# A change to a kernel

A Trainium2 kernel in raw Bass. Each change is traced through the code before it is run; then its result is given, and at the end why.

## The inputs

From the reference program:

~~~python
kernel_name = 'mk_prb_d1_jaxref_r8_2b4651'
_drawn_inputs = setup_inputs
def setup_inputs(seed: int=0):
    np.random.seed(seed)
    _w = jnp.asarray
    def _L0_attn_setup():
        import jax, jax.numpy as jnp
        import numpy as np
        B, N, D, H = (4, 512, 128, 16)
        HD = D // H
        def _kernel(x):
            return jax.nn.elu(x) + 1.0
        key = jax.random.key(seed)
        k1, k2, k3, k4 = jax.random.split(key, 4)
        x = jax.random.normal(k1, (B, N, D), dtype=jnp.float32)
        w_qkv = jax.random.normal(k2, (3 * D, D), dtype=jnp.float32) * (1.0 / np.sqrt(D))
        w_out = jax.random.normal(k3, (D, D), dtype=jnp.float32) * (1.0 / np.sqrt(D))
        b_out = jax.random.normal(k4, (D,), dtype=jnp.float32) * 0.01
        return {'x': x, 'w_qkv': w_qkv, 'w_out': w_out, 'b_out': b_out}
    _L0_attn_in = _L0_attn_setup()
    def _L0_ffn_setup():
        import jax, jax.numpy as jnp
        import numpy as np
        TOP_K = 2
        key = jax.random.key(seed)
        ks = jax.random.split(key, 5)
        B, S, H, I, E = (4, 256, 128, 512, 8)
        scale_hi = (2.0 / (H + I)) ** 0.5
        scale_he = (2.0 / (H + E)) ** 0.5
        return {'x': jax.random.normal(ks[0], (B, S, H), dtype=jnp.float32), 'router_w': jax.random.normal(ks[1], (E, H), dtype=jnp.float32) * scale_he, 'gate_w': jax.random.normal(ks[2], (E, I, H), dtype=jnp.float32) * scale_hi, 'up_w': jax.random.normal(ks[3], (E, I, H), dtype=jnp.float32) * scale_hi, 'down_w': jax.random.normal(ks[4], (E, H, I), dtype=jnp.float32) * scale_hi}
    _L0_ffn_in = _L0_ffn_setup()
    _d = {'L0_attn_x': _L0_attn_in['x'], 'L0_attn_w_qkv': _L0_attn_in['w_qkv'], 'L0_attn_w_out': _L0_attn_in['w_out'], 'L0_attn_b_out': _L0_attn_in['b_out'], 'L0_ffn_router_w': _L0_ffn_in['router_w'], 'L0_ffn_gate_w': _L0_ffn_in['gate_w'], 'L0_ffn_up_w': _L0_ffn_in['up_w'], 'L0_ffn_down_w': _L0_ffn_in['down_w']}
    _x0 = _d['L0_attn_x']
    _d['L0_attn_x'] = jax.random.normal(jax.random.fold_in(jax.random.key(seed), 1), (4, 512, 128), dtype=_x0.dtype)
    del _x0
    return _d
def setup_inputs(seed=0):
    import zlib
    import numpy as np
    out = dict(_drawn_inputs(seed))
    spreads = {}
    factors = {'L0_attn_b_out': 5.642}
    for name, (base, spread) in spreads.items():
        noise = np.random.default_rng([zlib.crc32(name.encode()), seed]).standard_normal(out[name].shape)
        drawn = base * np.exp(spread * noise) if base else spread * noise
        out[name] = jnp.asarray(drawn.astype(out[name].dtype))
    for name, factor in factors.items():
        out[name] = (out[name] * factor).astype(out[name].dtype)
    return out
~~~

## The kernel

This version passes the check below. Parts that the changes do not touch are left out, as marked.

~~~python
from contextlib import ExitStack
import numpy as np
import concourse.bass as bass
from concourse import mybir
F32 = mybir.dt.float32
F16 = mybir.dt.float16
I32 = mybir.dt.int32
U32 = mybir.dt.uint32
ALU = mybir.AluOpType
ACT = mybir.ActivationFunctionType
AX_X = mybir.AxisListType.X
P = 128
D = 128
NBATCH, SEQ = 4, 512
T = NBATCH * SEQ
NT = T // P
TPB = SEQ // P
H, HD = 16, 8
E, I = 8, 512
IC = I // P
TOP = 2
NS = (TOP * T + E * (P - 1)) // P
RING = 3
NR = NS // RING
NWORD = RING + 2
assert NR * RING == NS
NW = D + H
LN_EPS, Z_EPS = 1e-5, 1e-6
TAKEN = 1e30
NO_ROW = 2 * TOP * T
_SIZES = dict(ident=P, upper=P, ones=P, prefix=P, total=E, rev=E, tiles=NS, lanes=P, steps=NT,
              below=E * E, code=TOP * NT, heads=D, headsel=H)
COL, _at = {}, 0
for _name, _n in _SIZES.items():
    COL[_name] = (_at, _at + _n)
    _at += _n
NCONST = _at
WARM = 4
def constants():
    c = np.zeros((P, NCONST), np.float32)
    p = np.arange(P)
    def put(name, value):
        c[:, COL[name][0]:COL[name][1]] = value
    put("ident", np.eye(P))
# ... lines 45 to 50 left out
    put("tiles", np.arange(NS))
# ... lines 52 to 54 left out
    token = P * np.arange(NT)[None, :] + p[:, None] + 1
    put("code", np.concatenate([-token, token], 1))
    put("heads", (p[:, None] // HD) == (p[None, :] // HD))
    put("headsel", (p[:, None] // HD) == np.arange(H))
    return c
def moe_attention_block(nc, x, wqkv, wout, bout, router, gate, up, down, const, out):
    with ExitStack() as ctx:
        def sb(name, shape, dt=F32):
            return ctx.enter_context(nc.sbuf_tensor(name, shape, dt))
        def sem(name):
            return ctx.enter_context(nc.semaphore(name))
        bank = [ctx.enter_context(nc.psum_tensor(f"bank{n}", [P, 512], F32)) for n in range(8)]
        xn_rows = nc.dram_tensor("xn_rows", (T, D), F32, kind="Internal").ap()
        expert_rows = nc.dram_tensor("expert_rows", (TOP * T, D), F32, kind="Internal").ap()
        X = sb("X", [P, NT, D])
        XN = sb("XN", [P, NT, D])
        XNT = sb("XNT", [P, T])
        Wqkv = sb("Wqkv", [P, 3 * D])
# ... lines 73 to 78 left out
        K = sb("K", [P, NCONST])
# ... lines 80 to 90 left out
        PK = sb("PK", [P, NBATCH, SEQ])
        PQ = sb("PQ", [P, NBATCH, SEQ])
        V1 = sb("V1", [P, NT, D + 1])
        KVR = sb("KVR", [P, NBATCH, NW])
        den = sb("den", [P, 2, H])
        z = sb("z", [P, 2, H])
        O = sb("O", [P, NT, D])
        OT = sb("OT", [P, 2, SEQ])
        XB = sb("XB", [P, NT, D])
        top = sb("top", [P, TOP, NT])
        L2 = sb("L2", [P, NT, E])
        Ls = sb("Ls", [P, NT, E])
        Ex = sb("Ex", [P, NT, E])
# ... lines 104 to 108 left out
        OH = sb("OH", [P, TOP, NT, E])
        M16 = sb("M16", [P, NT * E], F16)
        psum2 = sb("psum2", [P, NT])
        WT = sb("WT", [P, TOP, NT, E])
# ... lines 113 to 122 left out
        base = sb("base", [P, E])
# ... lines 124 to 133 left out
        code = sb("code_of_slot", [P, NS])
        row1 = sb("row1", [P, NS])
        second = sb("second", [P, NS])
        pad = sb("pad", [P, NS])
        IDX = sb("IDX", [P, NS, 2], U32)
        ge = sb("ge", [P, NS, E])
        eid = sb("eid", [P, NS + 2])
        words = sb("words", [P, NR])
        word = sb("word", [P, NR], I32)
# ... lines 143 to 147 left out
        XG = sb("XG", [P, RING, D])
        XGT = sb("XGT", [P, RING, P])
        SG = sb("SG", [P, I])
        HG = sb("HG", [P, I])
        HT = sb("HT", [P, I])
        Y = sb("Y", [P, RING, D])
        Y01 = sb("Y01", [P, TOP, NT, D])
        def k_(name, n=None):
            a, b = COL[name]
            return K[:, a:b]
        def over_tiles(ap, n=NT):
            return ap.unsqueeze(1).to_broadcast([P, n, E])
        def over_experts(ap, n=NT):
            return ap.unsqueeze(2).to_broadcast([P, n, E])
# ... lines 162 to 173 left out
        xt_copied = sem("xt_copied")
        consts16 = sem("consts16")
        logits_made = sem("logits_made")
        shifted = sem("shifted")
        exp_ready = sem("exp_ready")
# ... lines 179 to 186 left out
        code_made = sem("code_made")
        index_ready = sem("index_ready")
        word_ready = sem("word_ready")
        mean_step = sem("mean_step")
        den_ready = sem("den_ready")
        k_made = sem("k_made")
        v_made = sem("v_made")
        q_made = sem("q_made")
        k_taken = sem("k_taken")
# ... lines 196 to 198 left out
        v_taken = sem("v_taken")
        q_taken = sem("q_taken")
        phik_ready = sem("phik_ready")
        phiq_ready = sem("phiq_ready")
        v_ones = sem("v_ones")
        kv_made = sem("kv_made")
        kv_ready = sem("kv_ready")
        num_made = sem("num_made")
        o_ready = sem("o_ready")
        ot_made = sem("ot_made")
        ot_copied = sem("ot_copied")
        proj_made = sem("proj_made")
        proj_added = sem("proj_added")
        xb_ready = sem("xb_ready")
# ... lines 213 to 233 left out
        out_d = out.rearrange("(q c p) d -> q p c d", p=P, c=TPB)
        def quarter(buf, q):
            return buf[:, q * TPB:(q + 1) * TPB, :]
        block = ctx.enter_context(nc.Block())
        @block.sync
        def _(sp):
            for q in range(0, NBATCH, 2):
                sp.dma_start(quarter(X, q), x_d[q]).then_inc(x_loaded[q], 16)
            sp.dma_start(Wr[:], router).then_inc(attn_weights_loaded, 16)
            sp.dma_start(Wqkv[:], wqkv).then_inc(attn_weights_loaded, 16)
            sp.dma_start(Wout[:], wout).then_inc(attn_weights_loaded, 16)
            sp.dma_start(Bout[:], bout.partition_broadcast(P)).then_inc(attn_weights_loaded, 16)
            sp.dma_start(Wg[:], gate).then_inc(gate_loaded, 16)
            sp.dma_start(Wu[:], up).then_inc(up_loaded, 16)
            sp.dma_start(Wd[:], down).then_inc(down_loaded, 16)
            for r in range(RING):
                sp.wait_ge(scattered[r], 16 * NR)
            for q in range(NBATCH):
                sp.dma_start(quarter(Y01[:, 0], q), er_d[0, q]).then_inc(first_loaded[q], 16)
            for q in range(NBATCH):
                sp.wait_ge(final_ready, q + 1)
                sp.dma_start(out_d[q], quarter(X, q)).then_inc(out_stored, 16)
            sp.wait_ge(out_stored, 16 * NBATCH)
        @block.scalar
        def _(act):
            for q in range(1, NBATCH, 2):
                act.dma_start(quarter(X, q), x_d[q]).then_inc(x_loaded[q], 16)
            act.dma_start(K[:], const).then_inc(const_loaded, 16)
            act.wait_ge(var_ready, 1)
            nc.scalar.activation(std[:], var[:], ACT.Sqrt).then_inc(std_ready, 1)
            for q in range(NBATCH):
                act.wait_ge(xt_made, q + 1)
                nc.scalar.copy(XNT[:, q * SEQ:(q + 1) * SEQ], bank[q % 2][:]).then_inc(xt_copied, 1)
                act.wait_ge(xn_ready, (q + 1) * TPB)
                act.dma_start(xn_d[q], quarter(XN, q)).then_inc(xn_stored, 16)
            act.wait_ge(shifted, 1)
            nc.scalar.activation(Ex[:], Ls[:], ACT.Exp).then_inc(exp_ready, 1)
            taken = [0]
            def phi_terms(source, ez, rz, done, done_value, b):
                if b >= 2:
                    act.wait_ge(done_value, b - 1)
                nc.scalar.activation(ez[:, b % 2], source, ACT.Relu, scale=-1.0).then_inc(negative, 1)
                taken[0] += 1
                nc.scalar.activation(rz[:, b % 2], source, ACT.Relu).then_inc(done[0], 1)
                act.wait_ge(negative, taken[0])
                nc.scalar.activation(ez[:, b % 2], ez[:, b % 2], ACT.Exp, scale=-1.0).then_inc(done[1], 1)
            for b in range(NBATCH):
                act.wait_ge(k_made, b + 1)
                phi_terms(bank[0][:], ek, rk, (k_taken, k_terms), phik_ready, b)
                act.wait_ge(v_made, b + 1)
                nc.scalar.copy(V1[:, b * TPB:(b + 1) * TPB, 0:D],
                               bank[1][:].rearrange("p (c d) -> p c d", d=D)).then_inc(v_taken, 1)
                act.wait_ge(q_made, b + 1)
                phi_terms(bank[2][:], eq, rq, (q_taken, q_terms), phiq_ready, b)
            nc.scalar.preload_act_table(ACT.Silu)
            for b in range(NBATCH):
                act.wait_ge(ot_made, b + 1)
                if b >= 2:
                    act.wait_ge(proj_made, b - 1)
                nc.scalar.copy(OT[:, b % 2], bank[2][:]).then_inc(ot_copied, 1)
            def activate(s, first=False):
                act.wait_ge(gate_made, s + 1)
                if not first:
                    act.wait_ge(hidden_ready, s)
                nc.scalar.activation(SG[:], bank[0][:], ACT.Silu).then_inc(silu_ready, 1)
                act.wait_ge(ht_made, s + 1)
                if not first:
                    act.wait_ge(y_made, s)
                nc.scalar.copy(HT[:], bank[2][:]).then_inc(ht_copied, 1)
            activate(0, first=True)
            with act.Fori(1, NS) as s:
                activate(s)
            for q in range(NBATCH):
                if q == 0:
                    for r in range(RING):
                        act.wait_ge(scattered[r], 16 * NR)
                act.dma_start(quarter(Y01[:, 1], q), er_d[1, q]).then_inc(second_loaded[q], 16)
        @block.gpsimd
        def _(pool):
            nc.gpsimd.memset(V1[:, :, D:D + 1], 1.0).then_inc(v_ones, 1)
            pool.wait_ge(const_loaded, 16)
            nc.gpsimd.tensor_copy(upper16[:], k_("upper"))
            nc.gpsimd.tensor_copy(ones16[:], k_("ones"))
            nc.gpsimd.tensor_copy(prefix16[:], k_("prefix"))
            nc.gpsimd.tensor_copy(total16[:], k_("total")).then_inc(consts16, 1)
            pool.wait_ge(consts16, 1)
            for q in range(NBATCH):
                pool.wait_ge(x_loaded[q], 16)
            pool.wait_ge(attn_weights_loaded, 64)
            nc.gpsimd.tensor_tensor(XB[:], X[:], Bout[:].unsqueeze(1).to_broadcast([P, NT, D]),
                                    ALU.add).then_inc(xb_ready, 1)
            def phi(b):
                for terms, ez, rz, to, done in ((k_terms, ek, rk, PK, phik_ready),
                                                (q_terms, eq, rq, PQ, phiq_ready)):
                    pool.wait_ge(terms, b + 1)
                    nc.gpsimd.tensor_tensor(to[:, b], ez[:, b % 2], rz[:, b % 2], ALU.add).then_inc(done, 1)
            for b in range(NBATCH):
                phi(b)
            pool.wait_ge(index_ready, 1)
            pool.wait_ge(xn_stored, 16 * NBATCH)
            def gather(r, tile):
                nc.gpsimd.tensor_copy(gidx[:, r], IDX[:, tile, 0:1]).then_inc(indices_copied, 1)
                pool.wait_ge(indices_copied, 1)
                nc.gpsimd.indirect_dma_start(
                    XG[:, r], None, xn_rows, bass.IndirectOffsetOnAxis(gidx[:, r], 0)).then_inc(gathered[r], 16)
                pool.sem_clear(indices_copied)
            def scatter(r, tile):
                nc.gpsimd.tensor_copy(sidx[:, r], IDX[:, tile, 1:2]).then_inc(indices_copied, 1)
                pool.wait_ge(indices_copied, 1)
                nc.gpsimd.indirect_dma_start(
                    expert_rows, bass.IndirectOffsetOnAxis(sidx[:, r], 0), Y[:, r], None,
                    bounds_check=TOP * T - 1, oob_is_err=False).then_inc(scattered[r], 16)
                pool.sem_clear(indices_copied)
            for r in range(RING):
                gather(r, slice(r, r + 1))
            with pool.Fori(0, NR - 1) as i:
                for r in range(RING):
                    s = i * RING + r
                    pool.wait_ge(xgt_made, s + 1)
                    gather(r, bass.ds(s + RING, 1))
                    pool.wait_ge(y_ready, s + 1)
                    scatter(r, bass.ds(s, 1))
            for r in range(RING):
                s = NS - RING + r
                pool.wait_ge(y_ready, s + 1)
                scatter(r, slice(s, s + 1))
            for r in range(RING):
                pool.wait_ge(scattered[r], 16 * NR)
        @block.vector
        def _(dve):
            steps = [0]
            def step(ins):
                steps[0] += 1
                ins.then_inc(dve_step, 1)
                dve.wait_ge(dve_step, steps[0])
# ... lines 369 to 388 left out
            v.tensor_copy(tiles16[:], k_("tiles").unsqueeze(2).to_broadcast([P, NS, TOP * NT]))
            v.tensor_copy(code16[:], k_("code"))
            v.tensor_copy(lanes16[:], k_("lanes").unsqueeze(2).to_broadcast(
                [P, P, TOP * NT])).then_inc(tables_ready, 1)
            dve.wait_ge(logits_made, NBATCH)
            L = bank[3][:, 0:NT * E].rearrange("p (t e) -> p t e", e=E)
            step(v.tensor_reduce(top[:, 0], L, AX_X, ALU.max))
            def choose(k, logits):
                step(v.tensor_tensor(cand[:], logits, over_experts(top[:, k]), ALU.is_ge))
                step(v.tensor_tensor(cand[:], cand[:], over_tiles(k_("rev")), ALU.mult))
                step(v.tensor_reduce(mark[:], cand[:], AX_X, ALU.max))
                step(v.tensor_tensor(OH[:, k], over_tiles(k_("rev")), over_experts(mark[:]), ALU.is_equal))
# ... lines 401 to 404 left out
            v.tensor_tensor(M16[:].rearrange("p (t e) -> p t e", e=E), OH[:, 0], OH[:, 1],
                            ALU.add).then_inc(chosen, 1)
            v.tensor_tensor(Ls[:], L, over_experts(top[:, 0]), ALU.subtract).then_inc(shifted, 1)
            dve.wait_ge(tot_made, 1)
            v.tensor_copy(tot16[:], bank[7][:, 256:384]).then_inc(tot_copied, 1)
            dve.wait_ge(exp_ready, 1)
            step(v.tensor_reduce(ssum[:], Ex[:], AX_X, ALU.add))
            step(v.reciprocal(rsum[:], ssum[:]))
# ... lines 413 to 416 left out
            step(v.reciprocal(psum2[:], psum2[:]))
            v.tensor_tensor(WTs[:], WTs[:], over_experts(psum2[:]), ALU.mult).then_inc(weights_ready, 1)
            dve.wait_ge(rank_made, 1)
            v.tensor_copy(cnt[:], bank[4][:, P:P + E])
            step(v.tensor_tensor(gt[:], bank[4][:, P:P + E].unsqueeze(2).to_broadcast([P, E, NT]),
# ... lines 422 to 434 left out
            step(v.tensor_copy(hilo16[:], hilo[:]))
            dve.wait_ge(tables_ready, 1)
            step(v.tensor_tensor(OHcode[:], tiles16[:], hilo16[:, 0:1].to_broadcast([P, NS, TOP * NT]),
                                 ALU.is_equal))
            v.tensor_tensor(OHcode[:], OHcode[:], code16[:].unsqueeze(1).to_broadcast([P, NS, TOP * NT]),
                            ALU.mult)
            v.tensor_tensor(OHlo[:], lanes16[:], hilo16[:, 1:2].to_broadcast([P, P, TOP * NT]),
                            ALU.is_equal).then_inc(onehot_ready, 1)
            dve.wait_ge(code_made, 1)
            step(v.tensor_copy(code[:], bank[3][:, P:P + NS]))
            step(v.scalar_tensor_tensor(row1[:], code[:], -1.0, code[:], ALU.mult, ALU.max))
            v.tensor_scalar(IDX[:, :, 0], row1[:], -1.0, 0.0, ALU.add, ALU.max)
            v.tensor_scalar(second[:], code[:], 0.0, float(T), ALU.is_gt, ALU.mult)
            step(v.tensor_scalar(pad[:], code[:], 0.0, float(NO_ROW), ALU.is_equal, ALU.mult))
            step(v.scalar_tensor_tensor(row1[:], row1[:], -1.0, second[:], ALU.add, ALU.add))
            v.tensor_tensor(IDX[:, :, 1], row1[:], pad[:], ALU.add).then_inc(index_ready, 1)
            step(v.tensor_tensor(ge[:], k_("tiles").unsqueeze(2).to_broadcast([P, NS, E]),
                                 over_tiles(base[:], NS), ALU.is_ge))
            step(v.memset(eid[:], 0.0))
            step(v.tensor_reduce(eid[:, 1:NS + 1], ge[:], AX_X, ALU.add))
            step(v.tensor_scalar(eid[:, 1:NS + 1], eid[:, 1:NS + 1], -1.0, None, ALU.add))
            def nth(m):
                return eid[:, m:m + (NR - 1) * RING + 1:RING]
            step(v.tensor_copy(words[:], nth(NWORD - 1)))
            for m in range(NWORD - 2, -1, -1):
                step(v.scalar_tensor_tensor(words[:], words[:], float(E), nth(m), ALU.mult, ALU.add))
            v.tensor_copy(word[:], words[:]).then_inc(word_ready, 1)
            def mean_weight(j):
                if j == 0:
                    dve.wait_ge(sumw_made, 1)
                    v.tensor_reduce(sumw[:], bank[7][:, 0:NT * E].rearrange("p (t e) -> p e t", e=E),
                                    AX_X, ALU.add).then_inc(mean_step, 1)
                    return
                dve.wait_ge(mean_step, j)
                if j == 1:
                    ins = v.tensor_scalar(cnt[:], cnt[:], 1.0, None, ALU.max)
                elif j == 2:
                    ins = v.reciprocal(cnt[:], cnt[:])
                elif j == 3:
                    ins = v.tensor_tensor(meanw[:], sumw[:], cnt[:], ALU.mult)
                elif j == 4:
                    ins = v.tensor_scalar(eid[:, 1:NS + 1], eid[:, 1:NS + 1], -1.0, float(E), ALU.mult, ALU.add)
                elif j == 5:
                    ins = v.tensor_tensor(ge[:], over_tiles(k_("rev"), NS), over_experts(eid[:, 1:NS + 1], NS),
                                          ALU.is_equal)
                elif j == 6:
                    ins = v.tensor_tensor(ge[:], ge[:], over_tiles(meanw[:], NS), ALU.mult)
                else:
                    ins = v.tensor_reduce(scale[:], ge[:], AX_X, ALU.add)
                ins.then_inc(mean_step, 1)
            mean_weight(0)
            for b in range(NBATCH):
                dve.wait_ge(kv_made, NBATCH)
                kv = bank[5][:, b * (D + 1):(b + 1) * (D + 1)] if b < 3 else bank[6][:, 0:D + 1]
                v.tensor_tensor(KVR[:, b, 0:D], kv[:, 0:D], k_("heads"), ALU.mult)
                v.tensor_tensor(KVR[:, b, D:NW], kv[:, D:D + 1].to_broadcast([P, H]), k_("headsel"),
                                ALU.mult).then_inc(kv_ready, 1)
            def add_projection(b):
                if b == 0:
                    dve.wait_ge(xb_ready, 1)
                dve.wait_ge(proj_made, b + 1)
                v.tensor_tensor(quarter(X, b), quarter(XB, b),
                                bank[b % 2][:].rearrange("p (c d) -> p c d", d=D),
                                ALU.add).then_inc(proj_added, 1)
            for j in range(NT // 2):
                dve.wait_ge(num_made, j + 1)
                nd = bank[6 + j % 2][:, 0:2 * NW].rearrange("p (c n) -> p c n", n=NW)
                v.tensor_scalar(den[:], nd[:, :, D:NW], Z_EPS, None, ALU.add).then_inc(den_ready, 1)
                if j:
                    mean_weight(j)
                dve.wait_ge(den_ready, j + 1)
                step(v.reciprocal(z[:], den[:]))
                v.tensor_tensor(O[:, 2 * j:2 * j + 2].rearrange("p c (h d) -> p c h d", d=HD),
                                nd[:, :, 0:D].rearrange("p c (h d) -> p c h d", d=HD),
                                z[:].unsqueeze(3).to_broadcast([P, 2, H, HD]),
                                ALU.mult).then_inc(o_ready, 1)
                if j % 2 == 1 and j >= 3:
                    add_projection(j // 2 - 1)
            add_projection(NBATCH - 1)
            def rows_copied(n, s):
                dve.wait_ge(xgt_made, s + 1)
                v.tensor_copy(XGT[:, n], bank[3][:, 0:P]).then_inc(xgt_copied, 1)
            def hidden(s, first=False):
                dve.wait_ge(silu_ready, s + 1)
                dve.wait_ge(up_made, s + 1)
                if not first:
                    dve.wait_ge(ht_made, s)
                v.tensor_tensor(HG[:], SG[:], bank[1][:], ALU.mult).then_inc(hidden_ready, 1)
            def result(r, s, turn, tile):
                dve.wait_ge(y_made, s + 1)
                if turn is not None:
                    dve.wait_ge(scattered[r], turn * 16)
                v.tensor_scalar(Y[:, r], bank[4][:, 0:D], scale[:, tile], None,
                                ALU.mult).then_inc(y_ready, 1)
            def turn(i, first=False, last=False):
                for r in range(RING):
                    s = i * RING + r
                    if not last or r + 2 < RING:
                        rows_copied((r + 2) % RING, s + 2)
                    if not last or r + 1 < RING:
                        hidden(s + 1)
                    result(r, s, None if first else i,
                           slice(s, s + 1) if first or last else bass.ds(s, 1))
            rows_copied(0, 0)
            rows_copied(1, 1)
            dve.wait_ge(mean_step, NT // 2)
            hidden(0, first=True)
            turn(0, first=True)
# ... lines 543 to 545 left out
            for q in range(NBATCH):
                dve.wait_ge(first_loaded[q], 16)
                v.tensor_tensor(quarter(X, q), quarter(X, q), quarter(Y01[:, 0], q),
                                ALU.add).then_inc(final_step, 1)
                dve.wait_ge(final_step, q + 1)
                dve.wait_ge(second_loaded[q], 16)
                v.tensor_tensor(quarter(X, q), quarter(X, q), quarter(Y01[:, 1], q),
                                ALU.add).then_inc(final_ready, 1)
        @block.tensor
        def _(pe):
# ... lines 556 to 560 left out
            def turn_in(q):
                if q >= 2:
                    pe.wait_ge(xt_copied, q - 1)
                for c in range(TPB):
                    t = q * TPB + c
                    pe.wait_ge(xn_ready, t + 1)
                    last = tp(bank[q % 2][:, c * P:(c + 1) * P], XN[:, t], ident)
                last.then_inc(xt_made, 1)
            def logits(q):
                pe.wait_ge(attn_weights_loaded, 64)
                pe.wait_ge(xt_copied, q + 1)
                for t in range(q * TPB, (q + 1) * TPB):
                    last = mm(bank[3][:, t * E:(t + 1) * E], XNT[:, t * P:(t + 1) * P], Wr[:],
                              start=True, stop=True)
                last.then_inc(logits_made, 1)
            turn_in(0)
            for q in range(1, NBATCH):
                turn_in(q)
                logits(q - 1)
            logits(NBATCH - 1)
            def kv_sum(b):
                pe.wait_ge(phik_ready, b + 1)
                pe.wait_ge(v_taken, b + 1)
                o = bank[5][:, b * (D + 1):(b + 1) * (D + 1)] if b < 3 else bank[6][:, 0:D + 1]
                for c in range(TPB):
                    last = mm(o, PK[:, b, c * P:(c + 1) * P], V1[:, b * TPB + c],
                              start=(c == 0), stop=(c == TPB - 1))
                last.then_inc(kv_made, 1)
            def project_in(b):
                for n, taken, made in ((1, k_taken, k_made), (2, v_taken, v_made)):
                    if b:
                        pe.wait_ge(taken, b)
                    for c in range(TPB):
                        t = b * TPB + c
                        last = mm(bank[n - 1][:, c * P:(c + 1) * P], XNT[:, t * P:(t + 1) * P],
                                  Wqkv[:, n * D:(n + 1) * D], start=True, stop=True)
                    last.then_inc(made, 1)
                if b:
                    pe.wait_ge(q_taken, b)
                mm(bank[2][:], Wqkv[:, 0:D], XNT[:, b * SEQ:(b + 1) * SEQ],
                   start=True, stop=True).then_inc(q_made, 1)
            project_in(0)
            pe.wait_ge(chosen, 1)
            pe.wait_ge(consts16, 1)
            mm(bank[7][:, 256:384], M16[:], ones16[:], start=True, stop=True).then_inc(tot_made, 1)
            mm(bank[4][:, 0:P], upper16[:], M16[:], start=True, stop=False)
            pe.wait_ge(tot_copied, 1)
            mm(bank[4][:, 0:P], tot16[:], prefix16[:], start=False, stop=True)
            mm(bank[4][:, P:P + E], tot16[:], total16[:], start=True, stop=True).then_inc(rank_made, 1)
            project_in(1)
            kv_sum(0)
            project_in(2)
            pe.wait_ge(weights_ready, 1)
            mm(bank[7][:, 0:NT * E], k_("ones"), WTs[:].rearrange("p t e -> p (t e)"),
               start=True, stop=True).then_inc(sumw_made, 1)
            kv_sum(1)
            pe.wait_ge(onehot_ready, 1)
            for c in range(TOP * NT):
                last = mm(bank[3][:, P:P + NS], OHlo[:, :, c], OHcode[:, :, c],
                          start=(c == 0), stop=(c == TOP * NT - 1))
            last.then_inc(code_made, 1)
            project_in(3)
            kv_sum(2)
            kv_sum(3)
            def numerators(j):
                if j == 0:
                    pe.wait_ge(kv_ready, NBATCH)
                if j >= 2:
                    pe.wait_ge(o_ready, j - 1)
                for c in range(2):
                    t = 2 * j + c
                    b = t // TPB
                    last = mm(bank[6 + j % 2][:, c * NW:(c + 1) * NW],
                              PQ[:, b, (t % TPB) * P:(t % TPB + 1) * P], KVR[:, b],
                              start=True, stop=True)
                last.then_inc(num_made, 1)
            def turn_out(b):
                pe.wait_ge(o_ready, 2 * b + 2)
                if b:
                    pe.wait_ge(ot_copied, b)
                for c in range(TPB):
                    last = tp(bank[2][:, c * P:(c + 1) * P], O[:, b * TPB + c], ident)
                last.then_inc(ot_made, 1)
            def project_out(b):
                pe.wait_ge(ot_copied, b + 1)
                if b >= 2:
                    pe.wait_ge(proj_added, b - 1)
                for c in range(TPB):
                    last = mm(bank[b % 2][:, c * P:(c + 1) * P], OT[:, b % 2, c * P:(c + 1) * P],
                              Wout[:], start=True, stop=True)
                last.then_inc(proj_made, 1)
            pe.wait_ge(phiq_ready, NBATCH)
            numerators(0)
            numerators(1)
            for b in range(NBATCH):
                if b + 1 < NBATCH:
                    numerators(2 * b + 2)
                turn_out(b)
                if b + 1 < NBATCH:
                    numerators(2 * b + 3)
                project_out(b)
            def rows_turned(r, s, turn, first=False):
                pe.wait_ge(gathered[r], turn * 16 + 16)
                if not first:
                    pe.wait_ge(xgt_copied, s)
                tp(bank[3][:, 0:P], XG[:, r], ident).then_inc(xgt_made, 1)
            def gate_up(made, taken, n, weights, r, s, e, first=False):
                pe.wait_ge(xgt_copied, s + 1)
                if not first:
                    pe.wait_ge(taken, s)
                mm(bank[n][:], XGT[:, r], weights[:, bass.ds(e * I, I)],
                   start=True, stop=True).then_inc(made, 1)
            def hidden_turned(s, first):
                pe.wait_ge(hidden_ready, s + 1)
                if not first:
                    pe.wait_ge(ht_copied, s)
                for c in range(IC):
                    last = tp(bank[2][:, c * P:(c + 1) * P], HG[:, c * P:(c + 1) * P], ident)
                last.then_inc(ht_made, 1)
            def lower(s, e, first=False):
                pe.wait_ge(ht_copied, s + 1)
                if not first:
                    pe.wait_ge(y_ready, s)
                for c in range(IC):
                    last = mm(bank[4][:, 0:D], HT[:, c * P:(c + 1) * P],
                              Wd[:, bass.ds(e * I + c * D, D)], start=(c == 0), stop=(c == IC - 1))
                last.then_inc(y_made, 1)
            def experts_of(n):
                w = pe.value_load(word[0:1, n], min_val=0, max_val=E ** NWORD - 1)
                return [(w // E ** m) % E for m in range(NWORD)]
            pe.wait_ge(proj_added, NBATCH)
            pe.wait_ge(word_ready, 1)
            pe.wait_ge(gate_loaded, 16)
            pe.wait_ge(up_loaded, 16)
# ... lines 695 to 722 left out
def kernel(L0_attn_x, L0_attn_w_qkv, L0_attn_w_out, L0_attn_b_out, L0_ffn_router_w, L0_ffn_gate_w,
# ... lines 724 to 726 left out
    def laid(a, shape=None):
        a = np.ascontiguousarray(a)
        return a if shape is None else a.reshape(shape)
# ... lines 730 to 741 left out
    args = [nc.dram_tensor(name, a.shape, F32, kind="ExternalInput").ap() for name, a in arrays.items()]
    out = nc.dram_tensor("out", (T, D), F32, kind="ExternalOutput").ap()
# ... lines 744 to 747 left out
~~~

## The check

Each version is built for the chip and then run in the instruction-level simulator with its race detector on. The run must end, and the outputs must be finite and agree with the reference within bounds. A version can fail by a data race, a semaphore race, a deadlock, NaN or inf, wrong values, a read of memory that it has not written, or a refusal by the build. The simulator fills memory that was never written with NaN and refuses most reads of bytes that still belong to an earlier tile.

## Change 1, to the kernel above

~~~diff
--- before.py
+++ after.py
@@ -24,12 +24,11 @@
 NR = NS // RING
 NWORD = RING + 2
 assert NR * RING == NS
-NW = D + H
 LN_EPS, Z_EPS = 1e-5, 1e-6
 TAKEN = 1e30
 NO_ROW = 2 * TOP * T
 _SIZES = dict(ident=P, upper=P, ones=P, prefix=P, total=E, rev=E, tiles=NS, lanes=P, steps=NT,
-              below=E * E, code=TOP * NT, heads=D, headsel=H)
+              below=E * E, code=TOP * NT, heads=D)
 COL, _at = {}, 0
 for _name, _n in _SIZES.items():
     COL[_name] = (_at, _at + _n)
@@ -55,7 +54,6 @@
     token = P * np.arange(NT)[None, :] + p[:, None] + 1
     put("code", np.concatenate([-token, token], 1))
     put("heads", (p[:, None] // HD) == (p[None, :] // HD))
-    put("headsel", (p[:, None] // HD) == np.arange(H))
     return c
 def moe_attention_block(nc, x, wqkv, wout, bout, router, gate, up, down, const, out):
     with ExitStack() as ctx:
@@ -91,10 +89,9 @@
         PK = sb("PK", [P, NBATCH, SEQ])
         PQ = sb("PQ", [P, NBATCH, SEQ])
         V1 = sb("V1", [P, NT, D + 1])
-        KVR = sb("KVR", [P, NBATCH, NW])
-        den = sb("den", [P, 2, H])
-        z = sb("z", [P, 2, H])
-        O = sb("O", [P, NT, D])
+        KVD = sb("KVD", [P, NBATCH, 2, D])
+        eps = sb("eps", [P, 1])
+        den = sb("den", [P, 2, SEQ])
         OT = sb("OT", [P, 2, SEQ])
         XB = sb("XB", [P, NT, D])
         top = sb("top", [P, TOP, NT])
@@ -188,7 +185,10 @@
         index_ready = sem("index_ready")
         word_ready = sem("word_ready")
         mean_step = sem("mean_step")
-        den_ready = sem("den_ready")
+        den_made = sem("den_made")
+        den_taken = sem("den_taken")
+        inverted = sem("inverted")
+        eps_ready = sem("eps_ready")
         k_made = sem("k_made")
         v_made = sem("v_made")
         q_made = sem("q_made")
@@ -205,8 +205,6 @@
         kv_ready = sem("kv_ready")
         num_made = sem("num_made")
         o_ready = sem("o_ready")
-        ot_made = sem("ot_made")
-        ot_copied = sem("ot_copied")
         proj_made = sem("proj_made")
         proj_added = sem("proj_added")
         xb_ready = sem("xb_ready")
@@ -234,6 +232,16 @@
         out_d = out.rearrange("(q c p) d -> q p c d", p=P, c=TPB)
         def quarter(buf, q):
             return buf[:, q * TPB:(q + 1) * TPB, :]
+        def turn_bank(q):
+            return bank[6 + q % 2]
+        def kv_bank(b):
+            return bank[5][:, b * (D + 1):(b + 1) * (D + 1)] if b < 3 else bank[2][:, 0:D + 1]
+        def num_bank(b):
+            return bank[(7, 4)[b % 2]]
+        def den_bank(b):
+            return bank[(6, 0)[b % 2]]
+        def proj_bank(b):
+            return bank[(1, 2)[b % 2]]
         block = ctx.enter_context(nc.Block())
         @block.sync
         def _(sp):
@@ -263,11 +271,9 @@
             nc.scalar.activation(std[:], var[:], ACT.Sqrt).then_inc(std_ready, 1)
             for q in range(NBATCH):
                 act.wait_ge(xt_made, q + 1)
-                nc.scalar.copy(XNT[:, q * SEQ:(q + 1) * SEQ], bank[q % 2][:]).then_inc(xt_copied, 1)
+                nc.scalar.copy(XNT[:, q * SEQ:(q + 1) * SEQ], turn_bank(q)[:]).then_inc(xt_copied, 1)
                 act.wait_ge(xn_ready, (q + 1) * TPB)
                 act.dma_start(xn_d[q], quarter(XN, q)).then_inc(xn_stored, 16)
-            act.wait_ge(shifted, 1)
-            nc.scalar.activation(Ex[:], Ls[:], ACT.Exp).then_inc(exp_ready, 1)
             taken = [0]
             def phi_terms(source, ez, rz, done, done_value, b):
                 if b >= 2:
@@ -285,12 +291,17 @@
                                bank[1][:].rearrange("p (c d) -> p c d", d=D)).then_inc(v_taken, 1)
                 act.wait_ge(q_made, b + 1)
                 phi_terms(bank[2][:], eq, rq, (q_taken, q_terms), phiq_ready, b)
+                if b == 0:
+                    act.wait_ge(shifted, 1)
+                    nc.scalar.activation(Ex[:], Ls[:], ACT.Exp).then_inc(exp_ready, 1)
             nc.scalar.preload_act_table(ACT.Silu)
+            act.wait_ge(eps_ready, 1)
             for b in range(NBATCH):
-                act.wait_ge(ot_made, b + 1)
+                act.wait_ge(den_made, b + 1)
                 if b >= 2:
-                    act.wait_ge(proj_made, b - 1)
-                nc.scalar.copy(OT[:, b % 2], bank[2][:]).then_inc(ot_copied, 1)
+                    act.wait_ge(o_ready, b - 1)
+                nc.scalar.activation(den[:, b % 2], den_bank(b)[:], ACT.Identity,
+                                     bias=eps[:]).then_inc(den_taken, 1)
             def activate(s, first=False):
                 act.wait_ge(gate_made, s + 1)
                 if not first:
@@ -311,6 +322,7 @@
         @block.gpsimd
         def _(pool):
             nc.gpsimd.memset(V1[:, :, D:D + 1], 1.0).then_inc(v_ones, 1)
+            nc.gpsimd.memset(eps[:], Z_EPS).then_inc(eps_ready, 1)
             pool.wait_ge(const_loaded, 16)
             nc.gpsimd.tensor_copy(upper16[:], k_("upper"))
             nc.gpsimd.tensor_copy(ones16[:], k_("ones"))
@@ -440,25 +452,6 @@
                             ALU.mult)
             v.tensor_tensor(OHlo[:], lanes16[:], hilo16[:, 1:2].to_broadcast([P, P, TOP * NT]),
                             ALU.is_equal).then_inc(onehot_ready, 1)
-            dve.wait_ge(code_made, 1)
-            step(v.tensor_copy(code[:], bank[3][:, P:P + NS]))
-            step(v.scalar_tensor_tensor(row1[:], code[:], -1.0, code[:], ALU.mult, ALU.max))
-            v.tensor_scalar(IDX[:, :, 0], row1[:], -1.0, 0.0, ALU.add, ALU.max)
-            v.tensor_scalar(second[:], code[:], 0.0, float(T), ALU.is_gt, ALU.mult)
-            step(v.tensor_scalar(pad[:], code[:], 0.0, float(NO_ROW), ALU.is_equal, ALU.mult))
-            step(v.scalar_tensor_tensor(row1[:], row1[:], -1.0, second[:], ALU.add, ALU.add))
-            v.tensor_tensor(IDX[:, :, 1], row1[:], pad[:], ALU.add).then_inc(index_ready, 1)
-            step(v.tensor_tensor(ge[:], k_("tiles").unsqueeze(2).to_broadcast([P, NS, E]),
-                                 over_tiles(base[:], NS), ALU.is_ge))
-            step(v.memset(eid[:], 0.0))
-            step(v.tensor_reduce(eid[:, 1:NS + 1], ge[:], AX_X, ALU.add))
-            step(v.tensor_scalar(eid[:, 1:NS + 1], eid[:, 1:NS + 1], -1.0, None, ALU.add))
-            def nth(m):
-                return eid[:, m:m + (NR - 1) * RING + 1:RING]
-            step(v.tensor_copy(words[:], nth(NWORD - 1)))
-            for m in range(NWORD - 2, -1, -1):
-                step(v.scalar_tensor_tensor(words[:], words[:], float(E), nth(m), ALU.mult, ALU.add))
-            v.tensor_copy(word[:], words[:]).then_inc(word_ready, 1)
             def mean_weight(j):
                 if j == 0:
                     dve.wait_ge(sumw_made, 1)
@@ -482,34 +475,56 @@
                 else:
                     ins = v.tensor_reduce(scale[:], ge[:], AX_X, ALU.add)
                 ins.then_inc(mean_step, 1)
+            def kv_blocks(b):
+                dve.wait_ge(kv_made, b + 1)
+                kv = kv_bank(b)
+                v.tensor_tensor(KVD[:, b, 0], kv[:, 0:D], k_("heads"), ALU.mult)
+                v.tensor_tensor(KVD[:, b, 1], kv[:, D:D + 1].to_broadcast([P, D]), k_("heads"),
+                                ALU.mult).then_inc(kv_ready, 1)
+            for b in range(NBATCH):
+                kv_blocks(b)
             mean_weight(0)
-            for b in range(NBATCH):
-                dve.wait_ge(kv_made, NBATCH)
-                kv = bank[5][:, b * (D + 1):(b + 1) * (D + 1)] if b < 3 else bank[6][:, 0:D + 1]
-                v.tensor_tensor(KVR[:, b, 0:D], kv[:, 0:D], k_("heads"), ALU.mult)
-                v.tensor_tensor(KVR[:, b, D:NW], kv[:, D:D + 1].to_broadcast([P, H]), k_("headsel"),
-                                ALU.mult).then_inc(kv_ready, 1)
+            dve.wait_ge(code_made, 1)
+            step(v.tensor_copy(code[:], bank[3][:, P:P + NS]))
+            step(v.scalar_tensor_tensor(row1[:], code[:], -1.0, code[:], ALU.mult, ALU.max))
+            v.tensor_scalar(IDX[:, :, 0], row1[:], -1.0, 0.0, ALU.add, ALU.max)
+            v.tensor_scalar(second[:], code[:], 0.0, float(T), ALU.is_gt, ALU.mult)
+            step(v.tensor_scalar(pad[:], code[:], 0.0, float(NO_ROW), ALU.is_equal, ALU.mult))
+            step(v.scalar_tensor_tensor(row1[:], row1[:], -1.0, second[:], ALU.add, ALU.add))
+            v.tensor_tensor(IDX[:, :, 1], row1[:], pad[:], ALU.add).then_inc(index_ready, 1)
+            step(v.tensor_tensor(ge[:], k_("tiles").unsqueeze(2).to_broadcast([P, NS, E]),
+                                 over_tiles(base[:], NS), ALU.is_ge))
+            step(v.memset(eid[:], 0.0))
+            step(v.tensor_reduce(eid[:, 1:NS + 1], ge[:], AX_X, ALU.add))
+            step(v.tensor_scalar(eid[:, 1:NS + 1], eid[:, 1:NS + 1], -1.0, None, ALU.add))
+            def nth(m):
+                return eid[:, m:m + (NR - 1) * RING + 1:RING]
+            step(v.tensor_copy(words[:], nth(NWORD - 1)))
+            for m in range(NWORD - 2, -1, -1):
+                step(v.scalar_tensor_tensor(words[:], words[:], float(E), nth(m), ALU.mult, ALU.add))
+            v.tensor_copy(word[:], words[:]).then_inc(word_ready, 1)
+            def divide(b):
+                dve.wait_ge(den_taken, b + 1)
+                v.reciprocal(den[:, b % 2], den[:, b % 2]).then_inc(inverted, 1)
+                mean_weight(2 * b + 1)
+                dve.wait_ge(inverted, b + 1)
+                dve.wait_ge(num_made, b + 1)
+                if b >= 2:
+                    dve.wait_ge(proj_made, b - 1)
+                v.tensor_tensor(OT[:, b % 2], num_bank(b)[:], den[:, b % 2], ALU.mult).then_inc(o_ready, 1)
+                if b + 1 < NBATCH:
+                    mean_weight(2 * b + 2)
             def add_projection(b):
                 if b == 0:
                     dve.wait_ge(xb_ready, 1)
                 dve.wait_ge(proj_made, b + 1)
                 v.tensor_tensor(quarter(X, b), quarter(XB, b),
-                                bank[b % 2][:].rearrange("p (c d) -> p c d", d=D),
+                                proj_bank(b)[:].rearrange("p (c d) -> p c d", d=D),
                                 ALU.add).then_inc(proj_added, 1)
-            for j in range(NT // 2):
-                dve.wait_ge(num_made, j + 1)
-                nd = bank[6 + j % 2][:, 0:2 * NW].rearrange("p (c n) -> p c n", n=NW)
-                v.tensor_scalar(den[:], nd[:, :, D:NW], Z_EPS, None, ALU.add).then_inc(den_ready, 1)
-                if j:
-                    mean_weight(j)
-                dve.wait_ge(den_ready, j + 1)
-                step(v.reciprocal(z[:], den[:]))
-                v.tensor_tensor(O[:, 2 * j:2 * j + 2].rearrange("p c (h d) -> p c h d", d=HD),
-                                nd[:, :, 0:D].rearrange("p c (h d) -> p c h d", d=HD),
-                                z[:].unsqueeze(3).to_broadcast([P, 2, H, HD]),
-                                ALU.mult).then_inc(o_ready, 1)
-                if j % 2 == 1 and j >= 3:
-                    add_projection(j // 2 - 1)
+            for b in range(NBATCH):
+                divide(b)
+                if b:
+                    add_projection(b - 1)
             add_projection(NBATCH - 1)
             def rows_copied(n, s):
                 dve.wait_ge(xgt_made, s + 1)
@@ -564,7 +579,7 @@
                 for c in range(TPB):
                     t = q * TPB + c
                     pe.wait_ge(xn_ready, t + 1)
-                    last = tp(bank[q % 2][:, c * P:(c + 1) * P], XN[:, t], ident)
+                    last = tp(turn_bank(q)[:, c * P:(c + 1) * P], XN[:, t], ident)
                 last.then_inc(xt_made, 1)
             def logits(q):
                 pe.wait_ge(attn_weights_loaded, 64)
@@ -573,92 +588,94 @@
                     last = mm(bank[3][:, t * E:(t + 1) * E], XNT[:, t * P:(t + 1) * P], Wr[:],
                               start=True, stop=True)
                 last.then_inc(logits_made, 1)
-            turn_in(0)
-            for q in range(1, NBATCH):
-                turn_in(q)
-                logits(q - 1)
-            logits(NBATCH - 1)
+            def project(b, n):
+                if n == 0:
+                    if b:
+                        pe.wait_ge(q_taken, b)
+                    mm(bank[2][:], Wqkv[:, 0:D], XNT[:, b * SEQ:(b + 1) * SEQ],
+                       start=True, stop=True).then_inc(q_made, 1)
+                    return
+                taken, made = ((k_taken, k_made), (v_taken, v_made))[n - 1]
+                if b:
+                    pe.wait_ge(taken, b)
+                for c in range(TPB):
+                    t = b * TPB + c
+                    last = mm(bank[n - 1][:, c * P:(c + 1) * P], XNT[:, t * P:(t + 1) * P],
+                              Wqkv[:, n * D:(n + 1) * D], start=True, stop=True)
+                last.then_inc(made, 1)
             def kv_sum(b):
                 pe.wait_ge(phik_ready, b + 1)
                 pe.wait_ge(v_taken, b + 1)
-                o = bank[5][:, b * (D + 1):(b + 1) * (D + 1)] if b < 3 else bank[6][:, 0:D + 1]
+                if b == 0:
+                    pe.wait_ge(v_ones, 1)
+                if b == NBATCH - 1:
+                    pe.wait_ge(q_taken, NBATCH)
                 for c in range(TPB):
-                    last = mm(o, PK[:, b, c * P:(c + 1) * P], V1[:, b * TPB + c],
+                    last = mm(kv_bank(b), PK[:, b, c * P:(c + 1) * P], V1[:, b * TPB + c],
                               start=(c == 0), stop=(c == TPB - 1))
                 last.then_inc(kv_made, 1)
-            def project_in(b):
-                for n, taken, made in ((1, k_taken, k_made), (2, v_taken, v_made)):
-                    if b:
-                        pe.wait_ge(taken, b)
-                    for c in range(TPB):
-                        t = b * TPB + c
-                        last = mm(bank[n - 1][:, c * P:(c + 1) * P], XNT[:, t * P:(t + 1) * P],
-                                  Wqkv[:, n * D:(n + 1) * D], start=True, stop=True)
-                    last.then_inc(made, 1)
-                if b:
-                    pe.wait_ge(q_taken, b)
-                mm(bank[2][:], Wqkv[:, 0:D], XNT[:, b * SEQ:(b + 1) * SEQ],
-                   start=True, stop=True).then_inc(q_made, 1)
-            project_in(0)
+            turn_in(0)
+            turn_in(1)
+            logits(0)
+            turn_in(2)
+            project(0, 1)
+            logits(1)
+            turn_in(3)
+            project(0, 2)
+            logits(2)
+            project(0, 0)
+            logits(3)
+            project(1, 1)
             pe.wait_ge(chosen, 1)
             pe.wait_ge(consts16, 1)
             mm(bank[7][:, 256:384], M16[:], ones16[:], start=True, stop=True).then_inc(tot_made, 1)
             mm(bank[4][:, 0:P], upper16[:], M16[:], start=True, stop=False)
+            project(1, 2)
             pe.wait_ge(tot_copied, 1)
             mm(bank[4][:, 0:P], tot16[:], prefix16[:], start=False, stop=True)
             mm(bank[4][:, P:P + E], tot16[:], total16[:], start=True, stop=True).then_inc(rank_made, 1)
-            project_in(1)
+            project(1, 0)
             kv_sum(0)
-            project_in(2)
+            project(2, 1)
+            project(2, 2)
+            project(2, 0)
             pe.wait_ge(weights_ready, 1)
             mm(bank[7][:, 0:NT * E], k_("ones"), WTs[:].rearrange("p t e -> p (t e)"),
                start=True, stop=True).then_inc(sumw_made, 1)
             kv_sum(1)
+            project(3, 1)
+            project(3, 2)
+            project(3, 0)
+            kv_sum(2)
+            kv_sum(3)
             pe.wait_ge(onehot_ready, 1)
             for c in range(TOP * NT):
                 last = mm(bank[3][:, P:P + NS], OHlo[:, :, c], OHcode[:, :, c],
                           start=(c == 0), stop=(c == TOP * NT - 1))
             last.then_inc(code_made, 1)
-            project_in(3)
-            kv_sum(2)
-            kv_sum(3)
-            def numerators(j):
-                if j == 0:
-                    pe.wait_ge(kv_ready, NBATCH)
-                if j >= 2:
-                    pe.wait_ge(o_ready, j - 1)
-                for c in range(2):
-                    t = 2 * j + c
-                    b = t // TPB
-                    last = mm(bank[6 + j % 2][:, c * NW:(c + 1) * NW],
-                              PQ[:, b, (t % TPB) * P:(t % TPB + 1) * P], KVR[:, b],
-                              start=True, stop=True)
-                last.then_inc(num_made, 1)
-            def turn_out(b):
-                pe.wait_ge(o_ready, 2 * b + 2)
-                if b:
-                    pe.wait_ge(ot_copied, b)
-                for c in range(TPB):
-                    last = tp(bank[2][:, c * P:(c + 1) * P], O[:, b * TPB + c], ident)
-                last.then_inc(ot_made, 1)
+            def divide(b):
+                pe.wait_ge(kv_ready, NBATCH)
+                pe.wait_ge(phiq_ready, b + 1)
+                if b == 0:
+                    pe.wait_ge(mean_step, 1)
+                if b >= 2:
+                    pe.wait_ge(o_ready, b - 1)
+                mm(den_bank(b)[:], KVD[:, b, 1], PQ[:, b], start=True, stop=True).then_inc(den_made, 1)
+                mm(num_bank(b)[:], KVD[:, b, 0], PQ[:, b], start=True, stop=True).then_inc(num_made, 1)
             def project_out(b):
-                pe.wait_ge(ot_copied, b + 1)
+                pe.wait_ge(o_ready, b + 1)
                 if b >= 2:
                     pe.wait_ge(proj_added, b - 1)
                 for c in range(TPB):
-                    last = mm(bank[b % 2][:, c * P:(c + 1) * P], OT[:, b % 2, c * P:(c + 1) * P],
+                    last = mm(proj_bank(b)[:, c * P:(c + 1) * P], OT[:, b % 2, c * P:(c + 1) * P],
                               Wout[:], start=True, stop=True)
                 last.then_inc(proj_made, 1)
-            pe.wait_ge(phiq_ready, NBATCH)
-            numerators(0)
-            numerators(1)
+            divide(0)
+            divide(1)
             for b in range(NBATCH):
-                if b + 1 < NBATCH:
-                    numerators(2 * b + 2)
-                turn_out(b)
-                if b + 1 < NBATCH:
-                    numerators(2 * b + 3)
                 project_out(b)
+                if b + 2 < NBATCH:
+                    divide(b + 2)
             def rows_turned(r, s, turn, first=False):
                 pe.wait_ge(gathered[r], turn * 16 + 16)
                 if not first:
~~~

### Trace

1. The hunks, in order.
 - Constants: `NW` and `headsel` go.
 - Buffers: `KVR`, `z`, `O` go. `KVD` [P,4,2,128] and `eps` [P,1] come, and `den` becomes [P,2,512].
 - Semaphores: `den_made`, `den_taken`, `inverted`, `eps_ready` come. `den_ready`, `ot_made`, `ot_copied` go.
 - Bank helpers: turn 6/7, kv 5 (b<3) and 2 (b=3), num 7/4, den 6/0, proj 1/2.
 - Scalar: the transpose copy reads `turn_bank(q)`, `Exp` moves after the b=0 phi, and `OT` copies become `Identity` with a bias.
 - GpSimd: `eps` memset.
 - Vector: `kv_blocks` comes before `mean_weight(0)` and the code block, with its wait changed from `NBATCH` to `b + 1`. `divide` replaces the numerator loop.
 - Tensor: projections interleave with turns and logits, the code matmuls move after the kv sums, and `divide` and `project_out` are rewritten.

2. Arithmetic. `KVD[:, b, 1]` is the key sum of row p, broadcast and masked by `heads`. The matmul with `PQ[:, b]` gives den[d, token] of the head of d, shape [128,512], one full bank. `KVD[:, b, 0]` gives the transposed numerator. Their quotient is already in the layout that `project_out` needs as lhsT, so no transpose is lost. `Z_EPS` enters through `bias=eps[:]`; Pool writes it and `act.wait_ge(eps_ready, 1)` orders the read. The values are right.

3. Operands and space. `v.tensor_tensor(OT..., num_bank(b)[:], den...)` has one PSUM input, and both `kv_blocks` instructions have one PSUM input and `K` from SBUF. Pool touches only SBUF. `O` freed 8192 bytes per partition; `KVD` adds 1792 and `den` less than 4096, so space shrinks. Any use of `headsel` in omitted lines cannot be seen.

4. Early Tensor order. Does `project(0, 1)` read `XNT` before its copy? `turn_in(2)` just before waits `xt_copied` >= 1, and `logits(0)` waited for all the weights. `turn_in(3)` waits 2, and `logits(3)` waits 4. Hence the `tot_made` matmul into bank 7 comes after Scalar's copy of turn 3 from bank 7.

5. Does moving `Exp` deadlock? Scalar needs `k_made`, `v_made`, `q_made` of 1, all issued before `logits(3)`. `shifted` needs `logits_made` 4, which needs nothing of Scalar after the four copies. Tensor's `project(1, 1)` needs `k_taken` 1. `tot_copied` follows `shifted`; `weights_ready` follows `exp_ready`. Each wait has an earlier producer, so this chain runs.

6. Accumulation in bank 4: `upper16` starts with `stop=False`, then `project(1, 2)` writes bank 1, then `tot16` adds to bank 4. Another bank's start does not clear bank 4's bits. The sumw matmul in bank 7 clears only bits, after `weights_ready`, which follows Vector's `tot_copied`.

7. Later kv sums. `kv_sum(3)` writes bank 2 and waits `q_taken` 4, so Scalar has read the last queries. `kv_sum(0)` waits `v_ones`. Bank 5 holds columns 0:129, 129:258 and 258:387 for b=0,1,2, each group closed before the next starts, so sums survive.

8. Who reads bank 5 while those sums are written? Vector now runs `dve.wait_ge(kv_made, b + 1)`. For b=0 it passes at 1, and `v.tensor_tensor(KVD[:, 0, 0], kv[:, 0:D], ...)` reads bank 5, all 128 partitions. Tensor's next write of bank 5 is `kv_sum(1)`, which waits only `phik_ready` 2 and `v_taken` 2, and earlier in its queue are `weights_ready` 1 and the waits of the `project(2, n)` calls for `k_taken`, `v_taken` and `q_taken` 2. Does one of these imply that the read is over? `weights_ready` comes before `onehot_ready` on Vector, and `kv_blocks(0)` comes after it. `phik_ready` is from Pool, and `k_taken`, `v_taken` and `q_taken` are from Scalar; none depends on `kv_ready`.

9. In the other direction, does Vector's position keep the read after the writes? Before `kv_blocks(0)` Vector waits `rank_made` and `tables_ready`, and neither follows `kv_sum(1)` or `kv_sum(2)`. Tensor waits `onehot_ready` only after `kv_sum(3)`. So the read for b=0 is unordered with the writes for b=1 and 2, and the read for b=1 with the write for b=2. Vector has long one-hot work first, so all sums may often be finished by then, but that is timing, not an order.

10. The columns differ, so no byte is shared. That does not close it: the Trainium skill's PSUM page says that two engines in the same bank and 32-partition quadrant collide even at disjoint columns, that the hardware raises an error instead of stalling, and that guarding must be by bank. The removed line `dve.wait_ge(kv_made, NBATCH)` supplied exactly that guard. This is a bank conflict that nothing orders.

11. The division. `divide(0)` on Tensor waits `kv_ready` 4 and `mean_step` 1, so sumw in bank 7 is read before num(0) overwrites it. Bank 4's rank reads precede `kv_ready`. Bank 0 for den(1): `phik_ready` 4 stands behind Scalar's reads of the last keys. Bank 6 was last read by turn 2's copy. Bank 1 is covered by `v_taken` 4, and bank 2 for proj(1) by `kv_ready` 4.

12. Trips of `divide`. For b=2 Tensor waits `o_ready` 1, so den bank 6 and num bank 7 have been read. Scalar waits `o_ready` 1 before rewriting `den[:, 0]`. Vector waits `proj_made` 1 before rewriting `OT[:, 0]`. For b=3 these are 2, 2 and 2. `project_out(2)` waits `proj_added` 1, which Vector gives after `divide(1)`; `project_out(3)` waits 2, given after `divide(2)`. No cycle arises.

13. `mean_weight` runs 1,2 / 3,4 / 5,6 / 7, and 0 earlier: eight increments, matching `wait_ge(mean_step, NT // 2)` with 8. Step 4 rewrites `eid` only after the words block. The code block's `code_made` wait comes after `kv_blocks`, while Tensor issues code matmuls without needing `kv_ready`; this does not hang.

14. Forecast. Values, waits, space and operands hold; the fault met first is the unordered bank 5 access between Vector's `kv_blocks(0)` or `kv_blocks(1)` and Tensor's following `kv_sum`. It is expected to be reported as a race. The remaining doubt is whether the run's timing or disjoint columns let it through.

Verdict before the run: it fails with a data race (chance of passing: 30 in 100).

### Result

The version failed with a data race.

~~~text
PsumBankConflict: PSUM bank conflict (core 0): DVE READ(bank5) and the earlier PE WRITE(bank5) both use PSUM bank 5, partitions 0-31, and nothing orders them: the earlier instruction is PE instruction #76 and engine DVE is only synchronized with PE instructions through #62.
Prior Instruction I-854 :  PE Matmult out=[dt.float32@bank5_set+129:[[512, 128], [1, 129]]] in=[dt.float32@V1_set+903:[[2064, 128], [1, 129]], dt.float32@PK_set+896:[[2048, 128], [1, 128]]] start_tensor_calc=False stop_tensor_calc=True tile_size=(128, 128) tile_position=(0, 0)  update:S[kv_made]++1
Current Instruction I-515 : DVE TensorTensor wait:S[kv_made]>=1 out=[dt.float32@KVD_set:[[1024, 128], [1, 128]]] in=[dt.float32@bank5_set:[[512, 128], [1, 128]], dt.float32@K_set+807:[[935, 128], [1, 128]]] op=AluOpType.mult 
~~~

## Trying a fix

Steps 8 to 10 found this fault. Vector's I-515 waits `S[kv_made]>=1` and reads `bank5` for b=0; PE's I-854, #76, writes at +129, `kv_sum(1)`, beyond the #62 known to Vector. The guard must count all four sums, also covering b=1.

~~~diff
--- before.py
+++ after.py
@@ -477,5 +477,5 @@
                 ins.then_inc(mean_step, 1)
             def kv_blocks(b):
-                dve.wait_ge(kv_made, b + 1)
+                dve.wait_ge(kv_made, NBATCH)
                 kv = kv_bank(b)
                 v.tensor_tensor(KVD[:, b, 0], kv[:, 0:D], k_("heads"), ALU.mult)
~~~

With `kv_made` at 4, every write of bank 5 precedes Vector's first read there, and no later instruction printed writes that bank. The new risk is a deadlock: `kv_sum(3)` needs `weights_ready` and Scalar and Pool results, all obtainable before `kv_blocks(0)`, and Tensor waits `kv_ready` only afterwards. The bank reuse in `divide` also appears ordered. A fault in unprinted lines or a later one hidden by this stop remains possible. Chance of passing: 88 in 100.

The patched version passed the check.

The run confirms that waiting for `NBATCH` removes the conflict without deadlock; the patched version was not run on a chip. It orders more than needed: "must count all four sums" is false, since only three go to bank 5 and `kv_sum(3)` goes to bank 2. The first three reads are held until that sum too, which the rule does not ask. By the code, a wait for 3 in `kv_blocks` for those batches, and 4 for the last, would be enough.

## Why change 1 failed

A VectorE read and a TensorE write of one PSUM bank and 32-partition quadrant must be ordered even where their columns differ; the rule is that of the Trainium skill's PSUM page. Before the change, one wait for all the sums ordered these reads.

A chip would be exposed too: such a meeting raises `PSUM_COLLISION` and can return wrong data. How often the two would overlap there was not run.

The trace in hindsight. The forecast of a race was right. Steps 8 to 10 decided it and hold: the lowered wait, no ordering in either direction, and a conflict by bank although columns differ. The doubt whether "timing or disjoint columns let it through" is settled: the checker objects to the missing order itself. Steps 8 and 9 could not see the left-out Vector lines before `kv_blocks(0)`; the message's `#62` shows that no wait in them orders this read.

To carry over. When a wait for all of several matmul groups is relaxed to one per group, check which groups share a PSUM bank and 32-partition quadrant: another engine's read of one group must be ordered with the writes of the others in that bank and quadrant, even at disjoint columns.
